# A change to a kernel

A Trainium2 kernel in raw Bass. Each change is traced through the code before it is run; then its result is given, and at the end why.

## The inputs

The reference program's inputs, by name, type and shape:

~~~text
x: float32 [64, 128, 128]
ctx_1024: float32 [64, 77, 128]
fside_BxSxS2_0: float32 [64, 128, 77]
mask_BxSxS2_ik1: int32 [64, 128, 77]
g_xattn: float32 [1]
g_ffn: float32 [1]
L0_xattn_wq_k: float32 [128, 128]
L0_xattn_wq_b: float32 [128]
L0_xattn_wk_k: float32 [128, 128]
L0_xattn_wk_b: float32 [128]
L0_xattn_wv_k: float32 [128, 128]
L0_xattn_wv_b: float32 [128]
L0_xattn_wo_k: float32 [128, 128]
L0_xattn_wo_b: float32 [128]
L0_ffn_expert_sel: float32 [32, 128]
L0_ffn_keys: float32 [32, 128, 64]
L0_ffn_values: float32 [32, 64, 128]
~~~

## The kernel

This version passes the check below. Parts that the changes do not touch are left out, as marked.

~~~python
from contextlib import ExitStack
import numpy as np
import concourse.bass as bass
from concourse import mybir
F32 = mybir.dt.float32
F16 = mybir.dt.float16
BF16 = mybir.dt.bfloat16
I32 = mybir.dt.int32
ALU = mybir.AluOpType
ACT = mybir.ActivationFunctionType
AX = mybir.AxisListType
ABSMAX = bass.bass_isa.ReduceOp.absmax
P = 128
B, S, D = 64, 128, 128
KEYS = 77
H, DH = 16, 8
QUADS = 4
KMAIN = 64
KREM = KEYS - KMAIN
HALF = H // 2
EXPERTS, FE, TOP = 32, 64, 4
BLOCKS = EXPERTS * FE // P
# ... lines 23 to 25 left out
UNROLL = 4
LAG = 4
X_CUTS = [0, 8, 36, 64]
MAIN_STEP = P + 2 * DH
REM_STEP = P + HALF * DH
# ... lines 31 to 35 left out
CHUNKS = [("rem", 0), ("main", 0), ("main", 1), ("main", 2),
          ("main", 3), ("rem", 1), ("main", 4), ("main", 5),
          ("main", 6), ("main", 7)]
SETS = [CHUNKS[0:4], CHUNKS[4:8], CHUNKS[8:10]]
def build(nc, x, ctx_in, fside, mask, g_xattn, g_ffn, wq, bq, wk, bk, wv, bv, wo, bo,
          expert_sel, keys, values, ident_c, headmask_c, remmask_c, gatesel_c, restart_c, out):
    with ExitStack() as stack:
        def sb(name, shape, dt=F32):
            return stack.enter_context(nc.sbuf_tensor(name, shape, dt))
        def sem(name):
            return stack.enter_context(nc.semaphore(name))
        def sems(name, n):
            return [sem(f"{name}{i}") for i in range(n)]
        ps = stack.enter_context(nc.psum_tensor("ps", [P, 8, 512], F32))
        bank_ct, bank_proj, bank_lg, bank_pt, bank_o = 0, 1, (2, 3), (4, 5, 6), 7
# ... lines 51 to 53 left out
        headmask = sb("headmask", [P, 4])
# ... lines 55 to 58 left out
        wo_g = sb("wo_g", [P, P])
        bias_q, bias_k, bias_qs = sb("bias_q", [P, 1]), sb("bias_k", [P, 1]), sb("bias_qs", [P, 1])
# ... lines 61 to 64 left out
        keys_raw = sb("keys_raw", [P, EXPERTS * FE])
        values_raw = sb("values_raw", [P, BLOCKS * P])
        keys_hi, keys_lo = sb("keys_hi", [P, EXPERTS * FE], F16), sb("keys_lo", [P, EXPERTS * FE], F16)
        values_hi, values_lo = sb("values_hi", [P, BLOCKS * P], F16), sb("values_lo", [P, BLOCKS * P], F16)
# ... lines 69 to 72 left out
        scaled = sb("scaled", [P, 2, P])
        scale_w, unscale_w = sb("scale_w", [P, 3]), sb("unscale_w", [P, 3])
        neg_unscale_sel, y_scale = sb("neg_unscale_sel", [P, 1]), sb("y_scale", [P, 2])
        x_all = sb("x_all", [P, B, D])
        bn1, bn2 = sb("bn1", [P, B, 6]), sb("bn2", [P, B, 6])
# ... lines 78 to 81 left out
        prob_g = sb("prob_g", [P, 2, KEYS])
        mask_in = sb("mask_in", [P, 2, KEYS], I32)
        negm = sb("negm", [P, 2, KEYS])
        xn = sb("xn", [P, 2, D])
        ct = sb("ct", [P, 2, 4 * P])
        qT = sb("qT", [P, 2, P])
        kv = sb("kv", [P, 2, KEYS + 2 * P])
        kblk = sb("kblk", [P, 2, 4, KEYS])
        vmain = sb("vmain", [P, 2, HALF * MAIN_STEP])
        vrem_m, vrem = sb("vrem_m", [P, 2, P]), sb("vrem", [P, 2, 2 * REM_STEP])
        soft = sb("soft", [P, 2, H, KEYS])
        negmax, sums = sb("negmax", [P, 2, H]), sb("sums", [P, 2, H])
        rsum = sb("rsum", [P, 2, H])
        wmain, wrem = sb("wmain", [P, 2, H, KMAIN]), sb("wrem", [P, 2, 2, P])
        wT = sb("wT", [P, 2, len(CHUNKS), P])
        rexp = sb("rexp", [P, H, DH])
        oT = sb("oT", [P, P])
        xb = sb("xb", [P, 2, D])
# ... lines 100 to 118 left out
        zeroed, tanh_done, gated_w = sem("zeroed"), sem("tanh_done"), sem("gated_w")
        bn1_ready = sem("bn1_ready")
        ctx_ld, g_ld, mask_ld = sems("ctx_ld", 2), sems("g_ld", 2), sems("mask_ld", 2)
        negm_ready, xn_ready = sem("negm_ready"), sem("xn_ready")
        ct_done, ct_copied, proj_done = sem("ct_done"), sem("ct_copied"), sem("proj_done")
        q_ready, k_copied, v_copied = sem("q_ready"), sem("k_copied"), sem("v_copied")
        kblk_ready, vmain_ready = sem("kblk_ready"), sem("vmain_ready")
        vremm_ready, vrem_ready = sem("vremm_ready"), sem("vrem_ready")
        lg_done, lg_masked = sems("lg_done", QUADS), sems("lg_masked", QUADS)
        max_ready = sems("max_ready", 2)
        shifted, exp_done = sem("shifted"), sems("exp_done", 2)
        sumb_ready, rsum_ready = sem("sumb_ready"), sem("rsum_ready")
        w_ready = sems("w_ready", 2)
        pt_done, pt_copied = sems("pt_done", 3), sems("pt_copied", 3)
        rexp_ready, pv_done, oT_ready = sem("rexp_ready"), sem("pv_done"), sem("oT_ready")
        r_done, xb_ready, x1_ready = sem("r_done"), sem("xb_ready"), sem("x1_ready")
        bn2_ready = sem("bn2_ready")
        var_ready, root_done, rstd_ready = sems("var_ready", 4), sems("root_done", 4), sems("rstd_ready", 4)
        sel_split, scaled_ready, keys_split = sem("sel_split"), sem("scaled_ready"), sem("keys_split")
# ... lines 138 to 148 left out
        def after(eng, semaphore, n):
            if not (isinstance(n, int) and n <= 0):
                eng.wait_ge(semaphore, n)
        def batch(t):
            return 0 <= t < B if isinstance(t, int) else True
        def group(i):
            return 0 <= i < GROUPS if isinstance(i, int) else True
        def steps(eng, step, extra=lambda t: None):
            for t in range(-1, UNROLL):
                step(t, t % 2, lambda d: (t + d) // 2 + 1)
                extra(t)
            with eng.Fori(1, B // UNROLL - 1) as i:
                for j in range(UNROLL):
                    step(i * UNROLL + j, j % 2, lambda d: i * (UNROLL // 2) + ((j + d) // 2 + 1))
            for t in range(B - UNROLL, B + 2):
# ... lines 164 to 174 left out
        def _(sp):
            sp.dma_start(x_all[:, 0:X_CUTS[1], :], x[:, 0:X_CUTS[1], :]).then_inc(x_in[0], 16)
            for dst, src in ((ident, ident_c), (wq_sb, wq), (wk_sb, wk), (wv_sb, wv), (wo_sb, wo),
                             (remmask, remmask_c), (headmask, headmask_c)):
                sp.dma_start(dst[:], src).then_inc(weights_in, 16)
            column = lambda v: v.rearrange("(d a) -> d a", a=1)
            everywhere = lambda v, m: v.rearrange("(a d) -> a d", a=1).broadcast_to([P, m])
            sp.dma_start(bias_q[:], column(bq)).then_inc(small_in, 16)
            sp.dma_start(bias_k[:], column(bk)).then_inc(small_in, 16)
# ... lines 184 to 187 left out
            def load(t, p):
                row = bass.ds(t, 1)
                if isinstance(t, int) and t == 0:
                    sp.wait_ge(zeroed, 1)
                after(sp, ct_done, t - 1)
                src = ctx_in[row, 0:KMAIN, :].rearrange("o k d -> (o k) d")
                sp.dma_start(ctx_main[0:KMAIN, p, :], src).then_inc(ctx_ld[p], 16)
                sp.dma_start(ctx_main[KMAIN:P, p, :], src).then_inc(ctx_ld[p], 16)
                src = ctx_in[row, KMAIN:KEYS, :].broadcast_to([HALF, KREM, D])
                sp.dma_start(ctx_rem[0:HALF * KREM, p, :], src).then_inc(ctx_ld[p], 16)
                after(sp, negm_ready, t - 1)
                sp.dma_start(mask_in[:, p, :], mask[row].rearrange("o s k -> (o s) k")).then_inc(mask_ld[p], 16)
                after(sp, w_ready[1], t - 1)
# ... lines 201 to 203 left out
            for c in range(1, len(X_CUTS) - 1):
                cut = slice(X_CUTS[c], X_CUTS[c + 1])
                sp.dma_start(x_all[:, cut, :], x[:, cut, :]).then_inc(x_in[c], 16)
            for dst, src in ((keys_raw, keys), (values_raw, values), (selT, expert_sel), (restart, restart_c),
                             (gatesel_f, gatesel_c)):
                sp.dma_start(dst[:], src).then_inc(experts_in, 16)
            load(2, 0)
            load(3, 1)
            with sp.Fori(1, B // UNROLL) as i:
                for j in range(UNROLL):
                    load(i * UNROLL + j, j % 2)
            outr = out.rearrange("(g j) s d -> s g j d", j=TILES)
            with sp.Fori(0, GROUPS // 2) as k:
                for p in range(2):
                    sp.wait_ge(y_ready, k * 2 + (p + 1))
                    sp.dma_start(outr[:, bass.ds(k * 2 + p, 1)].rearrange("s g j d -> s (g j) d"),
# ... lines 220 to 223 left out
        def _(pe):
            pe.wait_ge(weights_in, 16 * 7)
            def step(t, p, used):
                q = 1 - p
                if batch(t):
                    pe.wait_ge(q_ready, t + 1)
                    pe.wait_ge(kblk_ready, t + 1)
                def logits(r):
                    if r >= 2:
                        pe.wait_ge(lg_masked[r - 2], t + 1)
                    else:
                        after(pe, lg_masked[r + 2], t)
                    rows = slice(32 * r, 32 * r + 32)
                    pe.matmul(ps[:, bank_lg[r % 2], 0:4 * KEYS], qT[rows, p, :],
                              kblk[rows, p].rearrange("p a b -> p (a b)"),
                              start=True, stop=True).then_inc(lg_done[r], 1)
                def turn(n, u):
                    pe.wait_ge(w_ready[0], u + 1)
                    if n > 0:
                        pe.wait_ge(w_ready[1], u + 1)
                    after(pe, pt_copied[n], u)
                    for c, (kind, m) in enumerate(SETS[n]):
                        src = wrem[:, q, m, :] if kind == "rem" else \
# ... lines 247 to 265 stand in the diff
                        pe.wait_ge(xn_ready, t + 2)
                        pe.wait_ge(ctx_ld[q], used(1) * 48)
# ... lines 268 to 280 stand in the diff
                    xT, kT = ct[:, q, 0:P], ct[:, q, P + KMAIN:P + KMAIN + KEYS]
                    o = ps[:, bank_proj, :]
                    pe.matmul(o[:, 0:P], wq_sb[:], xT, start=True, stop=True)
                    pe.matmul(o[:, P:P + KEYS], wk_sb[:], kT, start=True, stop=True)
# ... lines 285 to 301 stand in the diff
                    pe.wait_ge(v_copied, B)
                after(pe, y_ready, i - 2)
                for j in range(TILES):
                    last = pe.transpose(ps[:, bank_xy, j * P:(j + 1) * P], x2[:, j, :], ident[:])
                last.then_inc(xt_done, 1)
            def select(i, p):
                pe.wait_ge(xhi_ready, i + 1)
# ... lines 309 to 315 stand in the diff
                    hi, lo = x2_hi[:, p, j * P:(j + 1) * P], x2_lo[:, p, j * P:(j + 1) * P]
                    pe.matmul(o, hi, sel_hi[:], start=True, stop=False)
                    pe.matmul(o, hi, sel_lo[:], start=False, stop=False)
                    last = pe.matmul(o, lo, sel_hi[:], start=False, stop=True)
                last.then_inc(sel_done, 1)
            def turn_g(i):
                pe.wait_ge(gparts_ready, i + 1)
                pe.wait_ge(egate_ready, i + 1)
                o = ps[0:96, bank_sg, 0:GT // 2].bitcast(BF16)
                for j in range(TILES):
                    last = pe.transpose(o[:, j * P:(j + 1) * P], gparts[:, j].rearrange("p a e -> p (a e)"),
                                        identb[:])
                last.then_inc(gt_done, 1)
            def up(i, f, p):
                n = i * BLOCKS + f
                if isinstance(i, int) and i == 0 and f == 0:
# ... lines 332 to 338 stand in the diff
                o = ps[:, bank_u[f % 2], :]
                pe.matmul(o, keys_hi[:, w], x2_hi[:, p, :], start=True, stop=False)
                pe.matmul(o, keys_hi[:, w], x2_lo[:, p, :], start=False, stop=False)
                pe.matmul(o, keys_lo[:, w], x2_hi[:, p, :], start=False, stop=True).then_inc(u_done, 1)
                after(pe, hid_ready, n - 1)
                pe.matmul(ps[:, bank_g[f % 2], :], gatesel[:, 2 * f:2 * f + 2, :].rearrange("p e f -> p (e f)"),
                          gT[:, p, :], start=True, stop=True).then_inc(gb_done, 1)
            def down(i, f, p):
                n = i * BLOCKS + f
                pe.wait_ge(hhi_ready, n + 1)
                pe.wait_ge(hlo_ready, n + 1)
                w, s = slice(f * P, (f + 1) * P), f % LAG
                if f == 0:
                    after(pe, y_copied, i - 1)
                    if isinstance(i, int) and i == 0:
                        pe.wait_ge(pt_copied[2], B)
                    if isinstance(i, int) and i == 1:
                        pe.wait_ge(x1_ready, B)
                o = ps[:, bank_y[p], :]
                pe.matmul(o, values_hi[:, w], hid_hi[:, s, :], start=(f == 0), stop=False)
                pe.matmul(o, values_lo[:, w], hid_hi[:, s, :], start=False, stop=False)
                pe.matmul(o, values_hi[:, w], hid_lo[:, s, :], start=False, stop=(f == BLOCKS - 1)).then_inc(down_done, 1)
            def turn_y(i):
                pe.wait_ge(y_copied, i + 1)
                pe.wait_ge(xlo_ready, min(i + 3, GROUPS) if isinstance(i, int) else i + 3)
                after(pe, y_ready, i)
                for j in range(TILES):
                    last = pe.transpose(ps[:, bank_xy, j * P:(j + 1) * P], yT[:, j * P:(j + 1) * P], ident[:])
                last.then_inc(yt_done, 1)
            def body(i, p):
                pe.wait_ge(gt_ready, i + 1)
                for f in range(BLOCKS):
# ... lines 371 to 373 left out
                    elif group(i - 1):
                        down(i - 1, BLOCKS + f - LAG, 1 - p)
                    if f == 8 and group(i - 1):
                        turn_y(i - 1)
                    if group(i + 1):
                        if f == 2:
                            turn_x(i + 1)
                        if f == 6:
                            select(i + 1, 1 - p)
                        if f == 14:
                            turn_g(i + 1)
# ... lines 385 to 392 stand in the diff
            for f in range(BLOCKS - LAG, BLOCKS):
                down(GROUPS - 1, f, 1)
            turn_y(GROUPS - 1)
        @block.scalar
        def _(act):
            def root(n, first, last):
                act.wait_ge(var_ready[n], 7)
                act.activation(norm_tmp[:, 5, first:last], norm_tmp[:, 4, first:last], ACT.Sqrt).then_inc(root_done[n], 1)
            act.wait_ge(small_in, 16 * 6)
            act.activation(gates_tanh[:], gates_in[:], ACT.Tanh).then_inc(tanh_done, 1)
            act.activation(bias_qs[:], bias_q[:], ACT.Copy, scale=DH ** -0.5).then_inc(tanh_done, 1)
            root(0, X_CUTS[0], X_CUTS[1])
            act.wait_ge(tanh_done, 2)
            def step(t, p, used):
                q = 1 - p
                def copy_set(n, u):
                    act.wait_ge(pt_done[n], u + 1)
                    after(act, pv_done, u - 1)
                    w = len(SETS[n]) * P
                    act.copy(wT[:, q, 4 * n:4 * n + len(SETS[n]), :].rearrange("p c k -> p (c k)"),
                             ps[:, bank_pt[n], 0:w]).then_inc(pt_copied[n], 1)
                def exponentials(first, last):
# ... lines 415 to 450 stand in the diff
                if batch(t):
# ... lines 452 to 457 stand in the diff
                act.copy(x2_hi[:, p, :], ps[:, bank_xy, :]).then_inc(xhi_ready, 1)
            def gate_exp(i):
                act.wait_ge(sel_done, i + 1)
                after(act, gate_steps, (i - 1) * GATE_STEPS + 1)
                act.activation(egate[:].rearrange("p j e -> p (j e)"), ps[:, bank_sg, 0:TILES * EXPERTS],
                               ACT.Exp, scale=neg_unscale_sel[:, 0:1]).then_inc(egate_ready, 1)
            def copy_g(i, p):
                act.wait_ge(gt_done, i + 1)
                after(act, gb_done, (i - 1) * BLOCKS + 1)
                act.copy(gT[:, p, :], ps[0:96, bank_sg, 0:GT // 2].bitcast(BF16)).then_inc(gt_ready, 1)
            def relu(i, f):
                n = i * BLOCKS + f
                act.wait_ge(u_done, n + 1)
                after(act, hid_ready, n - 1)
                act.activation(relu_u[:, f % 2, :], ps[:, bank_u[f % 2], :], ACT.Relu).then_inc(relu_done, 1)
            def high(i, f):
                n = i * BLOCKS + f
                act.wait_ge(hid_ready, n + 1)
                after(act, down_done, n - LAG + 1)
                act.copy(hid_hi[:, f % LAG, :], hid[:, f % LAG, :]).then_inc(hhi_ready, 1)
            def copy_y(i, p):
                act.wait_ge(down_done, (i + 1) * BLOCKS)
                after(act, yt_done, i)
                act.activation(yT[:], ps[:, bank_y[p], :], ACT.Copy, scale=y_scale[:, 1:2]).then_inc(y_copied, 1)
            def body(i, p):
                for f in range(BLOCKS):
# ... lines 484 to 486 left out
                    elif group(i - 1):
                        high(i - 1, BLOCKS - 1)
                    if f == 5 and group(i - 1):
                        copy_y(i - 1, 1 - p)
                    if isinstance(i, int) and i == 0 and f == 1:
# ... lines 492 to 499 left out
            def extra(t):
                if t == UNROLL - 2:
# ... lines 502 to 513 left out
            high(GROUPS - 1, BLOCKS - 1)
            copy_y(GROUPS - 1, 1)
        @block.vector
        def _(dve):
            dve.memset(ctx_rem[96:P], 0.0).then_inc(zeroed, 1)
            dve.memset(wrem[:], 0.0).then_inc(zeroed, 1)
            dve.memset(vmain[:], 0.0).then_inc(zeroed, 1)
            dve.memset(vrem[:], 0.0).then_inc(zeroed, 1)
            def token_stats(first, last):
                n = 4
                with dve.Fori(0, (last - first) // n) as k:
                    for j in range(n):
                        b = bass.ds(k * n + (first + j), 1)
                        dve.bn_stats(bn1[:, b, :].rearrange("p o d -> p (o d)"),
                                     x_all[:, b, :].rearrange("p o d -> p (o d)")).then_inc(bn1_ready, 1)
            def variance(n, bn, mean, first, last):
                cut, done = slice(first, last), var_ready[n]
                mean_sum, mean_diff, sq_sum, sq_diff, var_eps = (norm_tmp[:, k, cut] for k in range(5))
                me, qe, mo, qo = (bn[:, cut, k] for k in (1, 2, 4, 5))
                dve.tensor_tensor(mean_sum, me, mo, ALU.add).then_inc(done, 1)
                dve.tensor_tensor(mean_diff, me, mo, ALU.subtract).then_inc(done, 1)
                dve.tensor_tensor(sq_sum, qe, qo, ALU.add).then_inc(done, 1)
                dve.wait_ge(done, 1)
                dve.tensor_scalar(mean[:, cut], mean_sum, 0.5, None, ALU.mult).then_inc(done, 1)
                dve.wait_ge(done, 2)
                dve.scalar_tensor_tensor(sq_diff, mean_diff, 0.25, mean_diff, ALU.mult, ALU.mult).then_inc(done, 1)
                dve.wait_ge(done, 5)
                dve.scalar_tensor_tensor(var_eps, sq_sum, 1.0 / D, sq_diff, ALU.mult, ALU.add).then_inc(done, 1)
                dve.wait_ge(done, 6)
                dve.tensor_scalar(var_eps, var_eps, EPS, None, ALU.add).then_inc(done, 1)
            def rstd(n, out, first, last):
                cut, ready = slice(first, last), rstd_ready[n]
                var_eps, root, y, z = (norm_tmp[:, k, cut] for k in range(4, 8))
# ... lines 547 to 549 left out
                dve.tensor_tensor(z, y, y, ALU.mult).then_inc(ready, 1)
                dve.wait_ge(ready, 2)
                dve.tensor_tensor(z, z, var_eps, ALU.mult).then_inc(ready, 1)
                dve.wait_ge(ready, 3)
                dve.tensor_scalar(z, z, -0.5, 1.5, ALU.mult, ALU.add).then_inc(ready, 1)
                dve.wait_ge(ready, 4)
                dve.tensor_tensor(out[:, cut], y, z, ALU.mult).then_inc(ready, 1)
# ... lines 557 to 564 left out
            dve.tensor_scalar(wo_g[:], wo_sb[:], gates_tanh[:, 0:1], None, ALU.mult).then_inc(gated_w, 1)
            dve.tensor_scalar(bo_g[:], bo_rows[:], gates_tanh[:, 0:1], None, ALU.mult).then_inc(gated_w, 1)
            dve.tensor_tensor(bv_rem[:], bv_rows[:], remmask[:], ALU.mult).then_inc(gated_w, 1)
            rstd(0, rstd1, X_CUTS[0], X_CUTS[1])
            dve.wait_ge(zeroed, 4)
            def step(t, p, used):
                q = 1 - p
                def masked(r):
                    dve.wait_ge(lg_done[r], t + 1)
                    dve.tensor_tensor(soft[:, p, 4 * r:4 * r + 4, :],
                                      ps[:, bank_lg[r % 2], 0:4 * KEYS].rearrange("p (h k) -> p h k", h=4),
                                      negm[:, p, None, :].broadcast_to([P, 4, KEYS]), ALU.add).then_inc(lg_masked[r], 1)
                def negated_max(m):
# ... lines 578 to 630 stand in the diff
                    for e in range(2):
                        rows = slice(KMAIN * e, KMAIN * e + KMAIN)
                        pairs = lambda v: v.rearrange("p (m e d) -> p m e d", e=2, d=DH)[:, :, e, :]
# ... lines 634 to 646 stand in the diff
                    dve.tensor_reduce(magn[:, n:n + 1], src[:], AX.X, ALU.max,
                                      apply_absolute_value=True).then_inc(magn_ready, 1)
            def more_scales():
                dve.wait_ge(magn_shared, 1)
                dve.tensor_scalar(magn_exp[:], magn_all[:].bitcast(I32), EXP_MASK, None, ALU.bitwise_and).then_inc(exp_ready, 1)
                dve.wait_ge(exp_ready, 1)
                dve.tensor_scalar(magn_exp[:], magn_exp[:], float(LEAST_EXP << 23), None, ALU.max).then_inc(exp_ready, 1)
                dve.wait_ge(exp_ready, 2)
                dve.tensor_scalar(scale_w[:].bitcast(I32), magn_exp[:], -1.0, float((254 + SCALED_EXP) << 23),
                                  ALU.mult, ALU.add).then_inc(scale_ready, 1)
                dve.tensor_scalar(unscale_w[:].bitcast(I32), magn_exp[:], float(-(SCALED_EXP << 23)), None,
                                  ALU.add).then_inc(unscale_ready, 1)
                dve.wait_ge(scale_ready, 1)
                dve.tensor_scalar(sel_hi[:], selT[:], scale_w[:, 2:3], None, ALU.mult).then_inc(sel_split, 1)
                dve.wait_ge(sel_split, 1)
                dve.scalar_tensor_tensor(sel_lo[:], selT[:], scale_w[:, 2:3], sel_hi[:], ALU.mult, ALU.subtract).then_inc(sel_split, 1)
                dve.wait_ge(unscale_ready, 1)
                dve.tensor_scalar(neg_unscale_sel[:], unscale_w[:, 2:3], -1.0, None, ALU.mult).then_inc(unscale_ready, 1)
                dve.tensor_scalar(y_scale[:, 0:1], unscale_w[:, 0:1], unscale_w[:, 1:2], 1 / HIDDEN_SHIFT,
                                  ALU.mult, ALU.mult).then_inc(yscale_ready, 1)
                dve.wait_ge(yscale_ready, 1)
                dve.tensor_scalar(y_scale[:, 1:2], y_scale[:, 0:1], gates_tanh[:, 1:2], None, ALU.mult).then_inc(yscale_ready, 1)
            def normed(i):
                after(dve, xt_done, i)
                for j in range(TILES):
                    b = bass.ds(i * TILES + j, 1)
                    v = dve.tensor_scalar(x2[:, j, :], x_all[:, b, :].rearrange("p o d -> p (o d)"), mean2[:, b],
                                          rstd2[:, b], ALU.subtract, ALU.mult)
                v.then_inc(x2_ready, 1)
            def low_x(i, p):
                dve.wait_ge(xhi_ready, i + 1)
                after(dve, u_done, (i - 1) * BLOCKS + 1)
                dve.tensor_tensor(x2_lo[:, p, :], ps[:, bank_xy, :], x2_hi[:, p, :], ALU.subtract).then_inc(xlo_ready, 1)
            def chain(i, k):
                dve.wait_ge(gate_steps, i * GATE_STEPS + k)
            def gates(i):
                dve.wait_ge(egate_ready, i + 1)
                dve.tensor_scalar(dgate[:], egate[:], 1.0, None, ALU.add).then_inc(gate_steps, 1)
# ... lines 685 to 687 left out
            def gates_top(i):
                fourth = best[:, :, TOP - 1:TOP].broadcast_to([P, TILES, EXPERTS])
# ... lines 690 to 695 left out
            def gates_more(i):
                chain(i, 4)
                dve.tensor_reduce(n_above[:], above[:], AX.X, ALU.add).then_inc(gate_steps, 1)
                chain(i, 5)
                dve.tensor_tensor_scan(rank[:].rearrange("p j e -> p (j e)"), restart[:],
                                       equal[:].rearrange("p j e -> p (j e)"), 0.0, ALU.mult, ALU.add).then_inc(gate_steps, 1)
                chain(i, 7)
                dve.tensor_tensor(rank2[:], rank[:], n_above[:, :, None].broadcast_to([P, TILES, EXPERTS]),
                                  ALU.add).then_inc(gate_steps, 1)
                chain(i, 8)
                dve.scalar_tensor_tensor(taken[:], rank2[:], float(TOP), equal[:], ALU.is_le, ALU.mult).then_inc(gate_steps, 1)
                chain(i, 9)
                dve.tensor_tensor(kept[:], taken[:], above[:], ALU.add).then_inc(gate_steps, 1)
                chain(i, 10)
                after(dve, gt_done, i)
                dve.tensor_tensor(gsel[:], kept[:], gate[:], ALU.mult).then_inc(gate_steps, 1)
            def split_gates(i):
# ... lines 713 to 715 left out
                dve.tensor_tensor(grest1[:], gsel[:], gparts[:, :, 0, :], ALU.subtract).then_inc(gate_rest, 1)
# ... lines 717 to 719 left out
                dve.tensor_tensor(grest2[:], grest1[:], gparts[:, :, 1, :], ALU.subtract).then_inc(gate_rest, 1)
                dve.wait_ge(gate_rest, i * 3 + 3)
                dve.tensor_copy(gparts[:, :, 2, :], grest2[:]).then_inc(gparts_ready, 1)
            def hidden(i, f):
                n = i * BLOCKS + f
# ... lines 725 to 727 left out
                dve.tensor_tensor(hid[:, f % LAG, :], relu_u[:, f % 2, :], ps[:, bank_g[f % 2], :],
                                  ALU.mult).then_inc(hid_ready, 1)
            def residual(i, p, uses):
                dve.wait_ge(yt_done, i + 1)
                after(dve, stored[p], uses * 16)
                dve.tensor_tensor(y_out[:, p], ps[:, bank_xy, :].rearrange("p (j d) -> p j d", j=TILES),
                                  x_all[:, bass.ds(i * TILES, TILES), :], ALU.add).then_inc(y_ready, 1)
            def body(i, p, uses):
                for f in range(BLOCKS):
# ... lines 737 to 739 left out
                    if isinstance(i, int) and i == 0 and f == 3:
# ... lines 741 to 754 left out
            def extra(t):
# ... lines 756 to 768 left out
                if t == B - 2:
                    dve.wait_ge(bn2_ready, B // 2)
                    variance(2, bn2, mean2, 0, B // 2)
# ... lines 772 to 775 left out
                if t == B + 1:
# ... lines 777 to 780 left out
                    dve.wait_ge(bn2_ready, B)
                    variance(3, bn2, mean2, B // 2, B)
# ... lines 783 to 792 left out
        def _(pool):
# ... lines 794 to 796 left out
            pool.wait_ge(gated_w, 3)
            def step(t, p, used):
                q = 1 - p
                def weights(m, u, up, uses):
                    hs = slice(HALF * m, HALF * m + HALF)
                    pool.wait_ge(exp_done[m], u + 1)
                    pool.wait_ge(g_ld[up], uses * 16)
                    after(pool, pt_done[2], u - 1)
                    pool.tensor_tensor(wmain[:, up, hs, :], soft[:, up, hs, 0:KMAIN],
                                       prob_g[:, up, None, 0:KMAIN].broadcast_to([P, HALF, KMAIN]), ALU.mult)
                    pool.tensor_tensor(wrem[:, up, m, 0:HALF * KREM].rearrange("p (h k) -> p h k", h=HALF),
                                       soft[:, up, hs, KMAIN:KEYS],
                                       prob_g[:, up, None, KMAIN:KEYS].broadcast_to([P, HALF, KREM]), ALU.mult).then_inc(w_ready[m], 1)
                if batch(t + 1):
                    pool.wait_ge(mask_ld[q], used(1) * 16)
                    after(pool, lg_masked[3], t)
                if batch(t - 1):
                    weights(1, t - 1, q, used(-1))
                if batch(t + 1):
                    pool.tensor_scalar(negm[:, q, :], mask_in[:, q, :], -1.0, 1e9, ALU.add, ALU.mult).then_inc(negm_ready, 1)
                if batch(t - 2):
                    after(pool, x1_ready, t - 3)
                    pool.tensor_tensor(xb[:, p, :], x_all[:, bass.ds(t - 2, 1), :].rearrange("p o d -> p (o d)"), bo_g[:],
                                       ALU.add).then_inc(xb_ready, 1)
                if batch(t):
                    weights(0, t, p, used(0))
                    pool.wait_ge(vremm_ready, t + 1)
                    after(pool, pv_done, t - 1)
# ... lines 825 to 840 stand in the diff
                    pool.wait_ge(hid_ready, n + 1)
                    pool.wait_ge(hhi_ready, n + 1)
                    after(pool, down_done, n - LAG + 1)
                    pool.tensor_tensor(hid_lo[:, f % LAG, :], hid[:, f % LAG, :], hid_hi[:, f % LAG, :],
                                       ALU.subtract).then_inc(hlo_ready, 1)
            def extra(t):
                if t == 1:
                    pool.wait_ge(experts_in, 16 * 5)
                    pool.tensor_copy(gatesel[:], gatesel_f[:, :, None].broadcast_to([96, EXPERTS, FE])).then_inc(identb_ready, 1)
                if t == 2:
                    pool.wait_ge(magn_ready, 3)
                    pool.partition_all_reduce(magn_all[:], magn[:], P, ABSMAX).then_inc(magn_shared, 1)
                if t == 3:
                    pool.wait_ge(scale_ready, 1)
# ... lines 855 to 870 stand in the diff
        "L0_xattn_wo_k", "L0_xattn_wo_b", "L0_ffn_expert_sel", "L0_ffn_keys", "L0_ffn_values"]
def shape_constants():
    part, col = np.arange(P)[:, None], np.arange(P)[None, :]
    headmask = (part % 32 // DH == np.arange(4)[None, :]).astype(np.float32)
    remmask = (part // KREM == col // DH % HALF).astype(np.float32)
    gatesel = ((np.arange(96)[:, None] % EXPERTS == np.arange(EXPERTS)[None, :]) * HIDDEN_SHIFT).astype(np.float32)
    restart = np.broadcast_to((col % EXPERTS != 0), (P, P)).astype(np.float32)
    return {"c_ident": np.eye(P, dtype=np.float32), "c_headmask": headmask, "c_remmask": remmask,
            "c_gatesel": gatesel, "c_restart": np.ascontiguousarray(restart)}
def kernel(**inputs):
    import concourse.bacc as bacc
# ... lines 882 to 887 left out
    given["L0_ffn_values"] = inputs["L0_ffn_values"].reshape(BLOCKS, P, D).transpose(1, 0, 2).reshape(P, BLOCKS * D)
    arrays = {f"in_{n}": np.ascontiguousarray(given[n]) for n in _INS} | shape_constants()
    args = [nc.dram_tensor(n, a.shape, mybir.dt.from_np(a.dtype), kind="ExternalInput").ap() for n, a in arrays.items()]
    out = nc.dram_tensor("out_0", (B, S, D), F32, kind="ExternalOutput").ap()
# ... lines 892 to 894 left out
~~~

## The check

Each version is built for the chip and then run in the instruction-level simulator with its race detector on. The run must end, and the outputs must be finite and agree with the reference within bounds. A version can fail by a data race, a semaphore race, a deadlock, NaN or inf, wrong values, a read of memory that it has not written, or a refusal by the build. The simulator fills memory that was never written with NaN and refuses most reads of bytes that still belong to an earlier tile.

## Change 1, to the kernel above

~~~diff
--- before.py
+++ after.py
@@ -247,19 +247,19 @@
                             wmain[:, q, 2 * m:2 * m + 2, :].rearrange("p a b -> p (a b)")
                         last = pe.transpose(ps[:, bank_pt[n], c * P:(c + 1) * P], src, ident[:])
                     last.then_inc(pt_done[n], 1)
+                def heads(u, sets):
+                    for n in sets:
+                        pe.wait_ge(pt_copied[n], u + 1)
+                        for c, (kind, m) in enumerate(SETS[n]):
+                            lhsT = vrem[:, p, m * P:(m + 1) * P] if kind == "rem" else vmain[:, p, m * P:(m + 1) * P]
+                            last = pe.matmul(ps[:, bank_o, 0:P], lhsT, wT[:, p, 4 * n + c, :],
+                                             start=(n == 0 and c == 0), stop=(4 * n + c == len(CHUNKS) - 1))
+                    if n == len(SETS) - 1:
+                        last.then_inc(pv_done, 1)
                 if batch(t):
                     logits(0)
                     logits(1)
-                if batch(t - 1):
-                    turn(0, t - 1)
-                if batch(t - 2):
-                    pe.wait_ge(oT_ready, t - 1)
-                    pe.wait_ge(gated_w, 3)
-                    pe.matmul(ps[:, bank_o, 2 * P:3 * P], oT[:], wo_g[:], start=True, stop=True).then_inc(r_done, 1)
-                if batch(t):
-                    logits(2)
-                    logits(3)
-                if batch(t + 1) or batch(t - 1):
+                if batch(t + 1) or batch(t - 2):
                     o = ps[:, bank_ct, :]
                     after(pe, ct_copied, t + 1)
                     if batch(t + 1):
@@ -268,13 +268,18 @@
                         pe.transpose(o[:, 0:P], xn[:, q, :], ident[:])
                         pe.transpose(o[:, P:2 * P], ctx_main[:, q, :], ident[:])
                         last = pe.transpose(o[:, 2 * P:3 * P], ctx_rem[:, q, :], ident[:])
-                    if batch(t - 1):
-                        pe.wait_ge(rexp_ready, t)
+                    if batch(t - 2):
+                        pe.wait_ge(rexp_ready, t - 1)
                         last = pe.transpose(o[:, 3 * P:4 * P], rexp[:].rearrange("p h d -> p (h d)"), ident[:])
                     last.then_inc(ct_done, 1)
-                if batch(t - 1):
-                    turn(1, t - 1)
-                    turn(2, t - 1)
+                if batch(t - 2):
+                    pe.wait_ge(vmain_ready, t - 1)
+                    pe.wait_ge(vrem_ready, t - 1)
+                    after(pe, x1_ready, t - 2)
+                    heads(t - 2, [0])
+                if batch(t):
+                    logits(2)
+                    logits(3)
                 if batch(t + 1):
                     pe.wait_ge(ct_copied, t + 2)
                     after(pe, v_copied, t + 1)
@@ -285,17 +290,16 @@
                     pe.matmul(o[:, P + KEYS:2 * P + KEYS], ct[:, q, P:2 * P], wv_sb[:], start=True, stop=True)
                     pe.matmul(o[:, 2 * P + KEYS:3 * P + KEYS], ct[:, q, 2 * P:3 * P], wv_sb[:],
                               start=True, stop=True).then_inc(proj_done, 1)
+                if batch(t - 2):
+                    heads(t - 2, [1, 2])
                 if batch(t - 1):
-                    pe.wait_ge(vmain_ready, t)
-                    pe.wait_ge(vrem_ready, t)
-                    after(pe, x1_ready, t - 1)
-                    for n in range(3):
-                        pe.wait_ge(pt_copied[n], t)
-                        for c, (kind, m) in enumerate(SETS[n]):
-                            lhsT = vrem[:, q, m * P:(m + 1) * P] if kind == "rem" else vmain[:, q, m * P:(m + 1) * P]
-                            last = pe.matmul(ps[:, bank_o, 0:P], lhsT, wT[:, q, 4 * n + c, :],
-                                             start=(n == 0 and c == 0), stop=(4 * n + c == len(CHUNKS) - 1))
-                    last.then_inc(pv_done, 1)
+                    turn(0, t - 1)
+                    turn(1, t - 1)
+                    turn(2, t - 1)
+                if batch(t - 2):
+                    pe.wait_ge(oT_ready, t - 1)
+                    pe.wait_ge(gated_w, 3)
+                    pe.matmul(ps[:, bank_o, 2 * P:3 * P], oT[:], wo_g[:], start=True, stop=True).then_inc(r_done, 1)
             def turn_x(i):
                 pe.wait_ge(x2_ready, i + 1)
                 if isinstance(i, int) and i == 0:
@@ -309,7 +313,7 @@
                 pe.wait_ge(xlo_ready, i + 1)
                 if isinstance(i, int) and i == 0:
                     pe.wait_ge(sel_split, 2)
-                    pe.wait_ge(ct_copied, B + 2)
+                    pe.wait_ge(ct_copied, B + 3)
                 after(pe, gt_ready, i)
                 for j in range(TILES):
                     o = ps[:, bank_sg, j * EXPERTS:(j + 1) * EXPERTS]
@@ -332,7 +336,7 @@
                     for r in range(2):
                         pe.wait_ge(lg_masked[2 + r], B)
                         pe.wait_ge(pt_copied[r], B)
-                    pe.wait_ge(keys_split, BLOCKS)
+                    pe.wait_ge(keys_split, 2 * BLOCKS)
                     pe.wait_ge(identb_ready, 2)
                 after(pe, relu_done, n - 1)
                 w = slice(f * P, (f + 1) * P)
@@ -385,8 +389,8 @@
             def extra(t):
                 if t == B:
                     turn_x(0)
+                if t == B + 1:
                     select(0, 0)
-                if t == B + 1:
                     turn_g(0)
             steps(pe, step, extra)
             bodies(pe, body)
@@ -415,36 +419,25 @@
                     for h in range(first, last):
                         v = act.activation(soft[:, p, h, :], soft[:, p, h, :], ACT.Exp,
                                            bias=negmax[:, p, h:h + 1], accum_out=sums[:, p, h:h + 1])
-                    if last == HALF:
-                        v.then_inc(exp_done[0], 1)
-                if batch(t - 1):
-                    copy_set(0, t - 1)
-                    act.wait_ge(rsum_ready, t)
-                    after(act, ct_done, t + 1)
-                    act.copy(rexp[:], rsum[:, q, :, None].broadcast_to([P, H, DH])).then_inc(rexp_ready, 1)
-                if batch(t + 1) or batch(t - 1):
+                    v.then_inc(exp_done[0], 1)
+                if batch(t + 1) or batch(t - 2):
                     act.wait_ge(ct_done, t + 2)
                     after(act, proj_done, t)
-                    after(act, oT_ready, t - 2)
-                    cols = slice(0 if batch(t + 1) else 3 * P, 4 * P if batch(t - 1) else 3 * P)
+                    after(act, oT_ready, t - 3)
+                    cols = slice(0 if batch(t + 1) else 3 * P, 4 * P if batch(t - 2) else 3 * P)
                     act.copy(ct[:, q, cols], ps[:, bank_ct, cols]).then_inc(ct_copied, 1)
                 if batch(t):
                     act.wait_ge(max_ready[0], t + 1)
                     after(act, rsum_ready, t - 1)
-                    exponentials(0, HALF // 2)
-                if batch(t - 1):
-                    copy_set(1, t - 1)
-                    copy_set(2, t - 1)
-                if batch(t):
-                    exponentials(HALF // 2, HALF)
+                    exponentials(0, HALF)
                 if batch(t + 1):
                     act.wait_ge(proj_done, t + 2)
+                    after(act, kblk_ready, t)
+                    act.activation(kv[:, q, 0:KEYS], ps[:, bank_proj, P:P + KEYS], ACT.Identity,
+                                   bias=bias_k[:, 0:1]).then_inc(k_copied, 1)
                     after(act, lg_done[3], t)
                     act.activation(qT[:, q, :], ps[:, bank_proj, 0:P], ACT.Identity, scale=DH ** -0.5,
                                    bias=bias_qs[:, 0:1]).then_inc(q_ready, 1)
-                    after(act, kblk_ready, t)
-                    act.activation(kv[:, q, 0:KEYS], ps[:, bank_proj, P:P + KEYS], ACT.Identity,
-                                   bias=bias_k[:, 0:1]).then_inc(k_copied, 1)
                     after(act, vmain_ready, t)
                     after(act, vremm_ready, t)
                     act.copy(kv[:, q, KEYS:], ps[:, bank_proj, P + KEYS:P + KEYS + 2 * P]).then_inc(v_copied, 1)
@@ -452,6 +445,12 @@
                     act.wait_ge(shifted, t + 1)
                     o = soft[:, p, HALF:H, :].rearrange("p h k -> p (h k)")
                     act.activation(o, o, ACT.Exp).then_inc(exp_done[1], 1)
+                if batch(t - 1):
+                    act.wait_ge(rsum_ready, t)
+                    after(act, ct_done, t + 2)
+                    act.copy(rexp[:], rsum[:, q, :, None].broadcast_to([P, H, DH])).then_inc(rexp_ready, 1)
+                    for n in range(3):
+                        copy_set(n, t - 1)
             def copy_x(i, p):
                 act.wait_ge(xt_done, i + 1)
                 after(act, u_done, (i - 1) * BLOCKS + 1)
@@ -578,53 +577,44 @@
                     dve.wait_ge(lg_masked[2 * m + 1], t + 1)
                     dve.tensor_reduce(negmax[:, p, HALF * m:HALF * m + HALF], soft[:, p, HALF * m:HALF * m + HALF, :],
                                       AX.X, ALU.max, negate=True).then_inc(max_ready[m], 1)
-                if batch(t - 2):
-                    dve.wait_ge(pv_done, t - 1)
-                    dve.wait_ge(ct_copied, t + 1)
-                    after(dve, r_done, t - 2)
-                    dve.tensor_tensor(oT[:], ps[:, bank_o, 0:P], ct[:, p, 3 * P:4 * P], ALU.mult).then_inc(oT_ready, 1)
-                if batch(t):
-                    dve.wait_ge(negm_ready, t + 1)
-                    after(dve, w_ready[1], t - 1)
-                    masked(0)
-                if batch(t - 1):
-                    dve.wait_ge(exp_done[1], t)
-                    dve.tensor_reduce(sums[:, q, HALF:H], soft[:, q, HALF:H, :], AX.X, ALU.add).then_inc(sumb_ready, 1)
-                if batch(t):
-                    masked(1)
                 if batch(t + 1):
                     after(dve, ct_done, t)
                     b = bass.ds(t + 1, 1)
                     dve.tensor_scalar(xn[:, q, :], x_all[:, b, :].rearrange("p o d -> p (o d)"), mean1[:, b], rstd1[:, b],
                                       ALU.subtract, ALU.mult).then_inc(xn_ready, 1)
+                if batch(t):
+                    dve.wait_ge(negm_ready, t + 1)
+                    after(dve, w_ready[1], t - 1)
+                    masked(0)
+                    masked(1)
+                if batch(t - 1):
+                    dve.wait_ge(exp_done[1], t)
+                    dve.tensor_reduce(sums[:, q, HALF:H], soft[:, q, HALF:H, :], AX.X, ALU.add).then_inc(sumb_ready, 1)
+                if batch(t):
+                    after(dve, exp_done[0], t - 1)
+                    negated_max(0)
+                    masked(2)
                 if batch(t - 1):
                     dve.wait_ge(sumb_ready, t)
                     dve.wait_ge(exp_done[0], t)
                     after(dve, rexp_ready, t - 2)
                     dve.reciprocal(rsum[:, q, :], sums[:, q, :]).then_inc(rsum_ready, 1)
                 if batch(t):
-                    after(dve, exp_done[0], t - 1)
-                    negated_max(0)
-                if batch(t - 2):
-                    b = bass.ds(t - 2, 1)
-                    dve.wait_ge(r_done, t - 1)
-                    dve.wait_ge(xb_ready, t - 1)
-                    dve.tensor_tensor(x_all[:, b, :].rearrange("p o d -> p (o d)"), ps[:, bank_o, 2 * P:3 * P], xb[:, p, :],
-                                      ALU.add).then_inc(x1_ready, 1)
-                if batch(t):
-                    masked(2)
                     masked(3)
-                if batch(t - 2):
-                    dve.wait_ge(x1_ready, t - 1)
-                if batch(t):
                     negated_max(1)
-                if batch(t - 2):
-                    dve.bn_stats(bn2[:, b, :].rearrange("p o d -> p (o d)"),
-                                 x_all[:, b, :].rearrange("p o d -> p (o d)")).then_inc(bn2_ready, 1)
-                if batch(t):
                     dve.wait_ge(max_ready[1], t + 1)
                     dve.tensor_tensor(soft[:, p, HALF:H, :], soft[:, p, HALF:H, :],
                                       negmax[:, p, HALF:H, None].broadcast_to([P, HALF, KEYS]), ALU.add).then_inc(shifted, 1)
+                if batch(t + 1):
+                    dve.wait_ge(k_copied, t + 2)
+                    after(dve, lg_done[3], t)
+                    dve.tensor_tensor(kblk[:, q], kv[:, q, None, 0:KEYS].broadcast_to([P, 4, KEYS]),
+                                      headmask[:, :, None].broadcast_to([P, 4, KEYS]), ALU.mult).then_inc(kblk_ready, 1)
+                if batch(t - 2):
+                    dve.wait_ge(pv_done, t - 1)
+                    dve.wait_ge(ct_copied, t + 2)
+                    after(dve, r_done, t - 2)
+                    dve.tensor_tensor(oT[:], ps[:, bank_o, 0:P], ct[:, q, 3 * P:4 * P], ALU.mult).then_inc(oT_ready, 1)
                 if batch(t):
                     after(dve, pv_done, t - 1)
                     dve.wait_ge(v_copied, t + 1)
@@ -634,13 +624,19 @@
                         v = dve.tensor_tensor(vmain[rows, p, :].rearrange("p (m w) -> p m w", w=MAIN_STEP)[:, :, DH * e:DH * e + DH],
                                               pairs(kv[rows, p, KEYS:KEYS + P]), pairs(bv_rows[rows]), ALU.add)
                     v.then_inc(vmain_ready, 1)
+                if batch(t - 2):
+                    b = bass.ds(t - 2, 1)
+                    dve.wait_ge(r_done, t - 1)
+                    dve.wait_ge(xb_ready, t - 1)
+                    dve.tensor_tensor(x_all[:, b, :].rearrange("p o d -> p (o d)"), ps[:, bank_o, 2 * P:3 * P], xb[:, p, :],
+                                      ALU.add).then_inc(x1_ready, 1)
+                    dve.wait_ge(x1_ready, t - 1)
+                if batch(t):
                     after(dve, vrem_ready, t - 1)
                     dve.tensor_tensor(vrem_m[:, p, :], kv[:, p, KEYS + P:KEYS + 2 * P], remmask[:], ALU.mult).then_inc(vremm_ready, 1)
-                if batch(t + 1):
-                    dve.wait_ge(k_copied, t + 2)
-                    after(dve, lg_done[3], t)
-                    dve.tensor_tensor(kblk[:, q], kv[:, q, None, 0:KEYS].broadcast_to([P, 4, KEYS]),
-                                      headmask[:, :, None].broadcast_to([P, 4, KEYS]), ALU.mult).then_inc(kblk_ready, 1)
+                if batch(t - 2):
+                    dve.bn_stats(bn2[:, b, :].rearrange("p o d -> p (o d)"),
+                                 x_all[:, b, :].rearrange("p o d -> p (o d)")).then_inc(bn2_ready, 1)
             def scales():
                 dve.wait_ge(experts_in, 16 * 5)
                 for n, src in enumerate((keys_raw, values_raw, selT)):
@@ -825,16 +821,16 @@
                     halves = lambda v: v.rearrange("p (m w) -> p m w", m=2)
                     pool.tensor_tensor(halves(vrem[:, p, :])[:, :, 0:HALF * DH], halves(vrem_m[:, p, :]), halves(bv_rem[:]),
                                        ALU.add).then_inc(vrem_ready, 1)
-            def split_weights(i, cut):
-                pairs = ((0, keys_raw, keys_hi, keys_lo), (1, values_raw, values_hi, values_lo))
-                for n, src, hi, lo in pairs:
+            def split_part(i, cut, part):
+                n = part // 2
+                src, hi, lo = ((keys_raw, keys_hi, keys_lo), (values_raw, values_hi, values_lo))[n]
+                if part % 2 == 0:
                     scale = scale_w[:, n:n + 1].broadcast_to([P, P])
                     pool.tensor_tensor(hi[:, cut], src[:, cut], scale, ALU.mult)
                     pool.tensor_tensor(scaled[:, n, :], src[:, cut], scale, ALU.mult).then_inc(scaled_ready, 1)
-                pool.wait_ge(scaled_ready, i * 2 + 2)
-                for n, src, hi, lo in pairs:
-                    v = pool.tensor_tensor(lo[:, cut], scaled[:, n, :], hi[:, cut], ALU.subtract)
-                v.then_inc(keys_split, 1)
+                else:
+                    pool.wait_ge(scaled_ready, i * 2 + (n + 1))
+                    pool.tensor_tensor(lo[:, cut], scaled[:, n, :], hi[:, cut], ALU.subtract).then_inc(keys_split, 1)
             def body(i, p):
                 for f in range(BLOCKS):
                     n = i * BLOCKS + f
@@ -855,16 +851,16 @@
             for t in range(-1, UNROLL):
                 step(t, t % 2, lambda d: (t + d) // 2 + 1)
                 extra(t)
-            split_weights(0, slice(0, P))
+            for part in range(4):
+                split_part(0, slice(0, P), part)
             with pool.Fori(1, B // UNROLL - 1) as i:
                 for j in range(UNROLL):
                     step(i * UNROLL + j, j % 2, lambda d: i * (UNROLL // 2) + ((j + d) // 2 + 1))
-                    if j == 1:
-                        split_weights(i, bass.ds(i * P, P))
+                    split_part(i, bass.ds(i * P, P), j)
             for t in range(B - UNROLL, B + 2):
                 step(t, t % 2, lambda d: (t + d) // 2 + 1)
-                if t == B - UNROLL:
-                    split_weights(BLOCKS - 1, slice((BLOCKS - 1) * P, BLOCKS * P))
+                if t < B:
+                    split_part(BLOCKS - 1, slice((BLOCKS - 1) * P, BLOCKS * P), t % UNROLL)
             bodies(pool, body)
 _INS = ["x", "ctx_1024", "fside_BxSxS2_0", "mask_BxSxS2_ik1", "g_xattn", "g_ffn",
         "L0_xattn_wq_k", "L0_xattn_wq_b", "L0_xattn_wk_k", "L0_xattn_wk_b", "L0_xattn_wv_k", "L0_xattn_wv_b",
~~~

### Trace

1. Hunks in order.
   - PE: `heads(u, sets)` is added (`bank_o`, `vmain`, `vrem`, `wT`, `pt_copied`, `pv_done`). The `bank_ct` block's condition becomes `batch(t + 1) or batch(t - 2)`, with the `rexp` transpose one step later. `heads` is split in two around logits 2, 3 and the projections, the turns move to the end, and the `wo_g` matmul comes last.
   - PE `select`: `ct_copied` B+2 becomes B+3. PE `up`: `keys_split` BLOCKS becomes 2*BLOCKS. `select(0, 0)` moves to t == B+1.
   - ACT: the `ct` copy's condition becomes `batch(t + 1) or batch(t - 2)`, with the guard `oT_ready` t-3. The exponentials become one run. The k copy goes before the q copy. `rexp` and the three `copy_set` calls move to the end.
   - DVE: reordered. `oT` reads `ct[:, q]` and waits on `ct_copied` t+2.
   - Pool: `split_weights` becomes `split_part` in four parts.

2. Loop bounds. `steps` runs t = -1..3, then the Fori with t = 4..59, then `range(B - UNROLL, B + 2)`, that is 60..65 with B = 64. The last call is `step(65, ...)`.

3. `ct_done` and `ct_copied`. The guard `batch(t + 1) or batch(t - 2)` holds at t = -1 (batch 0), throughout the middle, at 63 (61), at 64 (62) and at 65 (63). That makes 67 increments, and the value after step t is t+2. PE's `after(pe, ct_copied, t + 1)` at t = 65 asks for 66, from step 64. The new `pe.wait_ge(ct_copied, B + 3)` = 67 agrees, provided ACT completes its copy at t = 65.

4. ACT's copy, wait by wait, in the extended block:
   `act.wait_ge(ct_done, t + 2)`, `after(act, proj_done, t)`, `after(act, oT_ready, t - 3)`.
   - t = -1: `proj_done` is skipped, since n <= 0.
   - t = 10: `proj_done` >= 10. It is raised in PE steps -1..8 (ten increments), so the older use of the slot `ct[:, q]` is finished.
   - t = 64: `proj_done` >= 64.
   - t = 65: `proj_done` >= 65.

   Can the last value be reached? The projections stand under `if batch(t + 1):` with `pe.wait_ge(ct_copied, t + 2)`, and end in one `.then_inc(proj_done, 1)`. `batch(t + 1)` holds for t = -1..62, which is 64 increments. The count stays at 64.

5. Could another increment or a clamp supply the 65th? `after` drops only an integer n <= 0, and 65 becomes a plain `eng.wait_ge(proj_done, 65)`. No other printed line raises `proj_done`. ACT's own `act.wait_ge(proj_done, t + 2)` peaks at 64 for t = 62, which agrees with a total of 64. In the old code the block's guard was `batch(t + 1) or batch(t - 1)`, whose last t was 64, so the old wait peaked at exactly 64. The widened guard adds t = 65 and the wait goes one past the total.

6. What follows on the queues. ACT is strict FIFO and its stream stops at this wait. `ct_copied` stays at 66. DVE at t = 65 has `dve.wait_ge(ct_copied, t + 2)` = 67 before `oT` for batch 63, so it stops too. PE then waits at `oT_ready` t-1 = 64, which never comes. No output group can be finished.

7. Does anything stop the run earlier? A middle step t = 10, for cycles. PE's transposes need `xn_ready` 12 (first in DVE's step) and `rexp_ready` 9 (end of ACT step 9). `heads(8, [0])` needs `vmain_ready` 9, `vrem_ready` 9, `x1_ready` 8 and `pt_copied[0]` 9, all from steps up to 9. The projections need `ct_copied` 12, from ACT at the start of its step 10. `heads(8, [1, 2])` needs `pt_copied` 9. The turns need `w_ready[1]` 10, which Pool raises early in step 10 from `exp_done[1]` 10. `r_done` needs `oT_ready` 9, and DVE reaches that after `kblk`, with `pv_done` 9 already issued before the turns. Pool's `vremm_ready` 11 comes from DVE after `x1_ready`, and `xb_ready` 9 is issued before Pool waits for it. There is no cycle here.

8. `bank_o`. `heads` opens with start=True on columns 0:P. The `wo_g` matmul, also start=True in that bank, would clear the written bits of an open group. It is issued after `heads(t - 2, [1, 2])`, when the group is closed, and waits on `oT_ready`, so DVE has read columns 0:P. The next `heads` waits on `x1_ready` t-2, so the read of 2P:3P is over as well.

9. Slots.
   - `wT[:, q]` is rewritten for u = t-1 under `after(act, pv_done, u - 1)`, which covers heads(t-3), its last reader.
   - `vmain[:, p]` for batch t waits on `pv_done` t-1, which covers heads(t-2). `vrem` has the same guard on Pool.
   - `rexp` is single. The new write waits on `ct_done` t+2, which is step t's transpose of rexp(t-2).
   - `ct[:, q, 3P:4P]` is last read by `oT` for t-4, whose count is t-3, as guarded.
   - `kv[:, q]` is covered by `kblk_ready`, `vmain_ready` and `vremm_ready`, all t.

10. Pool's splits. Parts 1 and 3 raise `keys_split` for i = 0, 1..14 and 15, giving 32 = 2*BLOCKS. `scaled_ready` reaches i*2+1 at part 0 and i*2+2 at part 2, which matches `i * 2 + (n + 1)`. Each part reads only what the previous one wrote on its own partitions.

11. Weighing. The buffers and the middle trips are ordered by the waits above, so no race is seen before the tail. Lines 164 to 174 are left out, but the printed range and DVE's and PE's `batch(t - 2)` work for batch 63 require step 65 to run. The fault is certain on every schedule: ACT at t = 65 waits for `proj_done` >= 65 while only 64 increments exist. The forecast is a hang.

Verdict before the run: it deadlocks (chance of passing: 3 in 100).

### Result

The version deadlocked.

~~~text
DeadlockException: Deadlock detected!
simulate(): machine quiescent with 5 timeline(s) still parked — deadlock:
  The program has branches, so an instruction said to be still to come may never run.
  Core 0: ACT is stuck at I-2800 (EventSemaphore, just before kernel.py:428): proj_done (Sem120) is 64 and must be >= 65. Everything found on this core that adds to it has run; PE I-833 (Matmult, kernel.py:291) is the last in program order.
  Core 0: DVE is stuck at I-4476 (EventSemaphore, just before kernel.py:617): ct_copied (Sem119) is 66 and must be >= 67. ACT I-2801 (TensorCopy, kernel.py:428) would add 1, but comes 1 instruction after I-2800, where ACT is stuck.
  Core 0: PE is stuck at I-979 (EventSemaphore, just before kernel.py:302): oT_ready (Sem153) is 63 and must be >= 64. DVE I-4477 (TensorTensor, kernel.py:617) would add 1, but comes 1 instruction after I-4476, where DVE is stuck.
  Core 0: PL is stuck at I-5765 (EventSemaphore, just before kernel.py:840): hid_ready (Sem192) is 0 and must be >= 1. DVE I-4531 (TensorTensor, kernel.py:724) would add 1, but comes 32 instructions after I-4476, where DVE is stuck; 95 more instructions would add to it.
  Core 0: SP is stuck at I-6263 (FusedRegOps, just before kernel.py:219): y_ready (Sem198) is 0 and must be >= 1. DVE I-4721 (TensorTensor, kernel.py:729) would add 1, but comes 139 instructions after I-4476, where DVE is stuck; 5 more instructions would add to it.
~~~

## Trying a fix

Steps 4 to 6 already hold the message: ACT's `after(act, proj_done, t)` asks 65 at t = 65, while `proj_done` ends at 64, so `ct_copied` stays 66. That copy touches only columns 3P:4P, which no projection reads. A repair must cap the count at B.

~~~diff
--- before.py
+++ after.py
@@ -423,5 +423,5 @@
                 if batch(t + 1) or batch(t - 2):
                     act.wait_ge(ct_done, t + 2)
-                    after(act, proj_done, t)
+                    after(act, proj_done, min(t, B) if isinstance(t, int) else t)
                     after(act, oT_ready, t - 3)
                     cols = slice(0 if batch(t + 1) else 3 * P, 4 * P if batch(t - 2) else 3 * P)
~~~

At t = 65 the wait now asks for 64, the full count of projections; every earlier count is unchanged. ACT then copies, `ct_copied` reaches 67, and DVE, PE and `select(0, 0)` can go on. The first run never reached the expert phase, so a race or wrong value there could still be hidden. ACT did pass its extra work for t = 64 without `select`, which makes a new cycle in the left-out lines unlikely. Chance of passing: 91 in 100.

The patched version passed the check.

The run confirms that the cap lets every queue end and that no second fault shows in the simulator; the patched version was not run on a chip. It cures the fault and gives up no overlap or part of the change. "A repair must cap the count at B" is too strong: at t = 65 the wait could be skipped. "The first run never reached the expert phase" is wrong for Pool, parked at `hid_ready` in `body`. The claim about ACT's extra work rests on left-out lines.

## Why change 1 failed

A wait above the final total of its semaphore is never met; the rule follows from the counts in the code and from the message. Before the change the block's guard was `batch(t + 1) or batch(t - 1)`, so its last wait asked for exactly the total. A chip would hang too (not run): the Trainium skill's page on debugging hangs lists unsatisfiable semaphore waits as a cause.

The trace in hindsight. The forecast was right, and by the real cause. Steps 4 and 5 decided it, and the figures that step 6 gave for DVE and PE are those of the message. Step 3's 67 increments hold only if ACT completes t = 65, as it says. Lines 164 to 174 are left out, so the call at t = 65 rested on the printed range; the message settles that it runs. It also shows that the steps before t = 65 did not hang. The closings on `bank_o`, the slots and Pool's parts are borne out by the patched version, in the simulator only. The last sentence of step 10 is wrong for parts 0 and 2: they read the raw weights and `scale_w`, and only parts 1 and 3 read what the part before wrote.

To carry over. When a change delays a stage of a software pipeline and so widens a block's guard by a trip, recompute at the new last trip every wait in that block against the final total of its semaphore, whose producer may stand under a narrower guard.
